# A change to a kernel

A Trainium2 kernel in raw Bass. Each change is traced through the code before it is run; then its result is given, and at the end why.

## The inputs

The reference program's inputs, by name, type and shape:

~~~text
L0_attn_x: float32 [8, 512, 128]
L0_attn_Wq: float32 [128, 128]
L0_attn_bq: float32 [128]
L0_attn_Wk: float32 [128, 128]
L0_attn_bk: float32 [128]
L0_attn_Wv: float32 [128, 128]
L0_attn_bv: float32 [128]
L0_attn_Wo: float32 [128, 128]
L0_attn_bo: float32 [128]
L0_ffn_W1: float32 [8, 128, 512]
L0_ffn_b1: float32 [8, 512]
L0_ffn_W2: float32 [8, 512, 128]
L0_ffn_b2: float32 [8, 128]
L0_ffn_Wr: float32 [128, 8]
L0_ffn_br: float32 [8]
L1_attn_Wq: float32 [128, 128]
L1_attn_Wk: float32 [128, 128]
L1_attn_Wv: float32 [128, 128]
L1_attn_Wo: float32 [128, 128]
L1_ffn_router_w: float32 [16, 128]
L1_ffn_router_b: float32 [16]
L1_ffn_w1: float32 [16, 128, 512]
L1_ffn_b1: float32 [16, 512]
L1_ffn_w2: float32 [16, 512, 128]
L1_ffn_b2: float32 [16, 128]
~~~

## The kernel

This version passes the check below. Parts that the changes do not touch are left out, as marked.

~~~python
from contextlib import ExitStack
import concourse.bass as bass
import numpy as np
from concourse import mybir
ALU = mybir.AluOpType
ACT = mybir.ActivationFunctionType
F32 = mybir.dt.float32
BF16 = mybir.dt.bfloat16
I32 = mybir.dt.int32
U32 = mybir.dt.uint32
AX_X = mybir.AxisListType.X
P = 128
D = 128
BATCHES, SEQ = 8, 512
TOKENS = BATCHES * SEQ
NT = TOKENS // P
GT = SEQ // P
NG = NT // GT
HEADS = 16
HD = D // HEADS
DFF = 512
FC = DFF // P
LN_EPS = 1e-5
ROOT_GUESS = float(0x5f3759df)
CAPACITY = -(-5 * TOKENS * 2 // (4 * 16))
E0, S0 = 8, 1
E1, S1 = 16, CAPACITY // P
MAIN, SHORT = 3, S1 - 3
MOE = [dict(E=E0, S=S0, tiles=TOKENS * 2 // (S0 * P) + E0 - 1), dict(E=E1, S=MAIN, tiles=2 * E1)]
assert CAPACITY == S1 * P and NG * E1 == P
PAIRS = 2 * TOKENS
REGION = 2 * TOKENS
PADDING = float(2 ** 20)
SPARE = MOE[0]["tiles"] * S0 * P - PAIRS
# ... lines 35 to 42 stand in the diff
PRODUCTS = PARTS * PARTS
QK_ROWS = PRODUCTS * HD
STACK = 96
M_ROW = QK_ROWS
HALF = 64
GROUPS = NG * 4
# ... lines 49 to 55 left out
LATE = 16
XCHUNKS = NG
# ... lines 58 to 63 stand in the diff
FRONTS = 4
ROOTS = NG - 2
KNOWN = 4
SOON = 25
LEAD = 4
# ... lines 69 to 78 stand in the diff
                    ("region", E1), ("spare", BLOCKS), ("segrow", NG * E0 + 1), ("segplace0", NG * E0), ("segplace1", NG * E0),
                    ("tile", 1), ("tilerow", 1), ("blockmask", D), ("headmask", HEADS),
                    ("rope_c", SEQ), ("rope_s", SEQ)]:
        out[name] = (at, n)
        at += n
    return out, at
# ... lines 85 to 117 left out
def weight_layout():
    at, out = 0, {}
# ... lines 120 to 123 left out
def build(nc, x_in, cst_in, w_in, ex0_in, ex1_in, out):
# ... lines 125 to 127 left out
    with ctx:
        def sb(name, shape, dt=F32):
            return ctx.enter_context(nc.sbuf_tensor(name, shape, dt))
        def sem(name):
            return ctx.enter_context(nc.semaphore(name))
# ... lines 133 to 136 left out
        LN = sb("LN", [P, 12, NT])
        MEAN, RSTD = LN[:, 0, :], LN[:, 1, :]
# ... lines 139 to 142 left out
        PS = ctx.enter_context(nc.psum_tensor("PS", [P, 8 * 512], F32))
        def bank(n, a=0, b=512):
            return PS[:, 512 * n + a:512 * n + b]
# ... lines 146 to 151 left out
        ident = cst("ident")
        arena = sb("arena", [P, ARENA])
# ... lines 154 to 170 left out
        cv = Carver()
# ... lines 172 to 184 left out
        SEG = cv([E0 + NG * E0 + 1])
# ... lines 186 to 188 left out
        TS = cv([1], I32)
        CNT = cv([E0], I32)
        ET0 = cv([1], I32)
        TS0 = cv([1], I32)
        FULL = cv([E0])
        TAKEN = cv([E0])
        XRB = cv([2, 2, GT, ROW])
        RKB = cv([2, GT * E0])
        shared = cv.at
        XR = cv([2, NT, ROW])
        assert cv.at == RING_AT
        WE = cv([RING, WROW])
# ... lines 201 to 206 stand in the diff
        LOWER = cv([E1, E1])
        behind = cv.at
        assert behind == BEHIND_AT
        cv = Carver()
        cv.at = shared
        QS = cv([QK_RING, 4, SEQ], BF16)
# ... lines 213 to 224 stand in the diff
        AT = cv([SEQ])
        assert cv.at == SPLIT_AT
        QF = cv([2, SEQ])
        QT = cv([2, SEQ])
        QR = cv([2, SEQ])
        QP = cv([PARTS, 2, SEQ], BF16)
        cv = Carver()
        cv.at = behind
# ... lines 233 to 244 left out
        FILL = sb("FILL", [P, S1, ROW])
        ones_bf = sb("ones_bf", [P, P], BF16)
        before_bf = sb("before_bf", [P, P], BF16)
        BUFS = [nc.dram_tensor("dispatched0", (E0 * REGION + SPARE, ROW), F32).ap(),
                nc.dram_tensor("dispatched1", (E1 * REGION, ROW), F32).ap(),
                nc.dram_tensor("dispatched2", (E1 * REGION, ROW), F32).ap()]
        YK = nc.dram_tensor("expert_out", (PAIRS + BLOCKS * P, D), F32).ap()
        QKD = nc.dram_tensor("qk_products", (BATCHES, 2, PRODUCTS, P, SEQ), BF16).ap()
        s_rows = [sem(f"rows_in{c}") for c in range(max(XCHUNKS, XRING))]
# ... lines 254 to 266 left out
        s_counts, s_tiles, s_tails = sem("counts_done"), sem("tiles_ready"), sem("tails_cleared")
        s_sum1, s_counts1, s_late = sem("last_choices_summed"), sem("late_counts_done"), sem("late_tiles_ready")
# ... lines 269 to 275 stand in the diff
        s_y, s_yc = sem("y_done"), sem("y_copied")
        s_yo = [sem(f"y_scattered{r}") for r in range(BLOCKS // S0 // PAIR)]
# ... lines 278 to 297 left out
        s_m, s_mr = sem("max_scores_done"), sem("max_done")
# ... lines 299 to 315 left out
        def ffn_of(L):
            return sum(k in (FFN0, FFN1) for k in SUBLAYERS[:L])
        FFNS = [k for k in SUBLAYERS if k in (FFN0, FFN1)]
        def moe_of(f):
            return MOE[0 if FFNS[f] == FFN0 else 1]
        def first_kind(f):
# ... lines 322 to 344 stand in the diff
            return sum(16 * size(f, tau) for tau in range(n) if sign_of(f, tau) == r)
        def shared_by(f):
            return PAIR if moe_of(f)["E"] == E0 else 1
        def sign_of(f, tau):
            return tau % out_ring(f) // shared_by(f)
        def out_ring(f):
            return BLOCKS // moe_of(f)["S"]
        def size(f, tau):
            return SHORT if moe_of(f)["E"] == E1 and tau >= E1 else moe_of(f)["S"]
# ... lines 354 to 365 left out
        def hidden_chunk(S, q):
            return bank(q, 0, S * P)
        def under_attention(L):
            return L > 0 and SUBLAYERS[L - 1] == ATTN
# ... lines 370 to 380 left out
            return min(MOE[0]["tiles"], ((b + 1) * GT * P * 2 + E0 * (S0 * P - 1)) // (S0 * P))
# ... lines 382 to 385 left out
        def begin(L):
            return early_tiles(L) if under_attention(L) else 0
        def outputs_of(L, b):
            return max(tiles_to(b), early_tiles(L) + E0 - 1 if early_tiles(L) else 0)
        def start_of(L, b):
            if b >= NG - 2:
                return MOE[0]["tiles"] + 1 + 4 * (b - NG + 2)
            if carries(L):
                return max(tiles_to(b) + 8 + b, early_tiles(L) + E0 + 6 + 4 * b)
            return max(tiles_to(b) + 12, early_tiles(L) + E0 + 10 + 4 * b)
# ... lines 396 to 399 left out
        def early_starting(L, c):
            return [b for b in range(combined_within(L)) if start_of(L, b) == c]
# ... lines 402 to 414 left out
            whole = min(moe_of(f)["tiles"], -(-n // shared_by(f)) * shared_by(f))
# ... lines 416 to 432 left out
        def _(sp):
            xs, n = x_in.rearrange("(t p) d -> p t d", p=P), NT // XCHUNKS
            for c in range(XCHUNKS):
                sp.dma_start(X[:, n * c:n * c + n, :], xs[:, n * c:n * c + n, :]).then_inc(s_rows[c], 16)
# ... lines 437 to 442 left out
            def clear_experts(buf, e, s_done):
                sp.dma_start(buf[e * REGION:e * REGION + CAPACITY, :].rearrange("(p r) c -> p r c", p=P),
# ... lines 445 to 451 stand in the diff
            sp.wait_ge(s_fill0, 1)
            for a in range(SPARE_AT, SPARE_AT + SPARE, S0 * P):
                sp.dma_start(BUFS[0][a:a + S0 * P, :].rearrange("(p r) c -> p r c", p=P),
                             FILL[:, 0:S0, :]).then_inc(s_cleared, 16)
# ... lines 456 to 458 left out
            def store_keys(b, n):
                sp.dma_start(QKD[b, 1, PARTS * n:PARTS * n + PARTS].rearrange("a r t -> r a t"),
                             QP[:, n, 1, :].unsqueeze(1).to_broadcast((P, PARTS, SEQ))).then_inc(s_qd, 16)
# ... lines 462 to 468 left out
            def load_stacks(G):
                b, g, r, z = G // 4, G % 4, G % QK_RING, G % HI_RING
                q, k = [QKD[b, w].rearrange("a (d h) t -> (a d) (h t)", h=HEADS) for w in range(2)]
                own = slice(4 * g * SEQ, 4 * (g + 1) * SEQ)
                upper = slice((4 * g + 2) * SEQ, 4 * (g + 1) * SEQ)
                if G >= HI_RING:
                    sp.wait_ge(s_m, 8 * (G - HI_RING) + 8)
                if G >= QK_RING:
                    sp.wait_ge(s_e, 16 * (G - QK_RING) + 16)
                sp.dma_start(QS[0:QK_ROWS, r].rearrange("r h t -> r (h t)"), q[:, own]).then_inc(s_st[r], 16)
                sp.dma_start(KS[0:QK_ROWS, r].rearrange("r h t -> r (h t)"), k[:, own]).then_inc(s_st[r], 16)
                sp.dma_start(QH[HALF:P, z].rearrange("r h t -> r (h t)"), q[0:HALF, upper]).then_inc(s_hi_in[z], 16)
                sp.dma_start(KH[HALF:P, z].rearrange("r h t -> r (h t)"), k[0:HALF, upper]).then_inc(s_hi_in[z], 16)
# ... lines 482 to 511 stand in the diff
                    for u in range(2):
                        sp.wait_ge(s_batch[u], 16 * 2 * GT * ((KNOWN + 1 - u) // 2))
# ... lines 514 to 528 stand in the diff
                        sp.wait_ge(s_batch[u], 16 * 2 * GT * (NG // 2))
                else:
# ... lines 531 to 542 stand in the diff
                    first_stacks()
# ... lines 544 to 552 left out
            def sixteen(L):
                f = ffn_of(L)
                T0, tiles = TILES0[f], MOE[1]["tiles"]
# ... lines 556 to 568 left out
                def rows_in(tau):
                    if tau < tiles:
                        r, S_ = tau % XRING, size(f, tau)
                        sp.dma_start(XP[:, r, 0:S_, :], buf[bass.ds(row_of(tau), S_ * P), :]
                                     .rearrange("(j p) c -> p j c", p=P)).then_inc(s_rows[r], 16)
                def expert_in(tau):
                    sp.dma_start(WE[:, tau % RING, :], ex1_in[bass.ds(expert_of(tau), 1)].rearrange("o p n -> p (o n)"))\
                      .then_inc(s_we[tau % RING], 16)
# ... lines 577 to 581 left out
                for tau in range(RING, tiles):
                    sp.wait_ge(s_yc, T0 + tau - (RING - 1))
# ... lines 584 to 588 left out
            def attention(L):
                def max_rows(G):
                    r = G % QK_RING
                    sp.wait_ge(s_nmt, G + 1)
                    rows = QS[M_ROW:M_ROW + 2, r].rearrange("o h (a t) -> o (h a) t", t=P)
                    for n in range(BLOCKS32):
                        sp.dma_start(rows[:, :, 32 * n:32 * n + 32], NMT[32 * n:32 * n + 32, :]).then_inc(s_nmi[r], 16)
# ... lines 596 to 600 left out
                for G in range(-1, GROUPS):
                    b, g = G // 4, G % 4
                    if HI_RING <= G + 3 < GROUPS:
# ... lines 604 to 606 left out
                    if 0 <= G + 1 < GROUPS:
                        max_rows(G + 1)
                    if 0 <= G < E1:
                        clear_experts(BUFS[2], G, s_cleared2)
                    if g == 0 and batch(b + 1):
# ... lines 612 to 619 stand in the diff
                elif kind == FFN1:
                    sixteen(L)
                elif kind == ATTN:
# ... lines 623 to 625 left out
        def _(pool):
            nc.gpsimd.memset(FILL[:, :, 0:D], 0.0).then_inc(s_zero, 1)
            chain = Chain(pool, s_pool_chain)
            pool.wait_ge(s_zero, 1)
            pool.memset(FILL[:, :, D:D + 1], PADDING).then_inc(s_fill0, 1)
# ... lines 631 to 636 left out
            def moe(L):
                f = ffn_of(L)
                m, T0 = moe_of(f), TILES0[ffn_of(L)]
                S, tiles = m["S"], m["tiles"]
# ... lines 641 to 647 left out
                def scatter(tau):
                    r, at = sign_of(f, tau), tau % out_ring(f) * S
                    pool.wait_ge(s_id, T0 + tau + 1)
                    pool.wait_ge(s_yc, T0 + tau + 1)
                    pool.nop(nofuse=True)
                    for s in range(at, at + size(f, tau)):
                        pool.indirect_dma_start(YK, bass.IndirectOffsetOnAxis(ap=ID[:, s:s + 1], axis=0),
                                                YS[:, s, :], None).then_inc(s_yo[r], 16)
# ... lines 656 to 750 left out
            def route_rows(L, r):
                u, t0 = r % 2, r * GT
                cols = slice(t0, t0 + GT)
                rows = XRB[:, u]
# ... lines 755 to 762 left out
                pool.tensor_copy(rows[:, 1, :, 0:D], rows[:, 0, :, 0:D]).then_inc(s_row, 1)
            def route_send(L, r, step=None):
# ... lines 765 to 774 left out
                if r == KNOWN - 1:
                    more.then_inc(s_known, 1)
                    pool.wait_ge(s_known, first_kind(f) + 1)
# ... lines 778 to 789 left out
            def send_rows(L, r, step=None):
                u, t0, n = r % 2, r * GT, NG * ffn_of(L) + r + 1
                rows = XRB[:, u]
                pool.wait_ge(s_slot, n)
                pool.wait_ge(s_row, n)
                for j in range(GT):
                    for k in range(2):
                        if step is not None:
                            pool.wait_ge(s_mr, min(2 * (step + 2 * j + k) + 8 * AHEAD, 8 * GROUPS))
                        pool.indirect_dma_start(BUFS[0], bass.IndirectOffsetOnAxis(ap=SLOT[:, k, t0 + j:t0 + j + 1], axis=0),
                                                rows[:, k, j, :], None).then_inc(s_batch[u], 16)
# ... lines 801 to 808 left out
        def _(act):
# ... lines 810 to 821 left out
            def front_single(b):
# ... lines 823 to 825 left out
                for j in range(GT):
                    t = b * GT + j
                    ins = act.activation(XS[:, b % 2, j, :], X[:, t, :], ACT.Identity,
                                         bias=LN[:, 8, t:t + 1], scale=RSTD[:, t:t + 1])
                ins.then_inc(s_l1x, 1)
            def scale_rows(b, z):
                act.wait_ge(s_fn, z + b + 1)
                for j in range(GT):
                    t = b * GT + j
                    ins = act.activation(XR[:, 0, t, 0:D], X[:, t, :], ACT.Identity,
                                         bias=LN[:, 8, t:t + 1], scale=RSTD[:, t:t + 1])
# ... lines 837 to 841 left out
            def route(L):
# ... lines 843 to 847 left out
                for b in range(NG):
                    scale_rows(b, 0)
# ... lines 850 to 863 stand in the diff
            def clear_tails(f):
                act.wait_ge(s_fill0, 1)
                act.wait_ge(s_tiles, first_kind(f) + 1)
                for e in range(E0 // 2, E0):
                    end = act.value_load(CNT[0:1, e:e + 1], min_val=e * REGION, max_val=e * REGION + TOKENS)
                    act.dma_start(BUFS[0][bass.ds(end, S0 * P), :].rearrange("(p r) c -> p r c", p=P),
                                  FILL[:, 0:S0, :]).then_inc(s_tails, 16)
            def moe(L):
                f = ffn_of(L)
                m = moe_of(f)
# ... lines 874 to 883 stand in the diff
                    act.wait_ge(s_ft, NG + b + 1)
                    act.activation(XT[:, b % 2, :], bank(7), ACT.Copy).then_inc(s_fc, 1)
                def first_rows():
                    act.wait_ge(s_d0, 1)
                    for j in range(GT):
                        ins = act.activation(XS[:, 0, j, :], X[:, j, :], ACT.Identity,
                                             bias=LN[:, 8, j:j + 1], scale=RSTD[:, j:j + 1])
# ... lines 891 to 935 left out
            def attention(L):
# ... lines 937 to 949 left out
                def ranks(r, n=7):
                    act.wait_ge(s_rank, NG * ffn_of(L + 1) + r + 1)
# ... lines 952 to 956 left out
                def last_rows():
                    rows = XRB[:, (NG - 1) % 2]
                    act.wait_ge(s_xs2, NG)
                    act.activation(rows[:, 1, :, 0:D], rows[:, 0, :, 0:D], ACT.Copy).then_inc(s_row, 1)
# ... lines 961 to 1002 left out
                for G in range(4 - EARLY, GROUPS + 1):
                    for j in range(4):
                        step(G, j)
                f, r = ffn_of(L + 1), NG - 1
                ranks(NG - 2, 2)
                out_rows(r)
                last_deviation()
# ... lines 1010 to 1015 stand in the diff
                for tau in range(4, BEGUN):
                    tile_gelus(f, tau)
            def linear(L):
                f = ffn_of(L + 1)
                def centre(rows, b, s, s_mid, n):
                    act.wait_ge(s, n)
                    for j in range(GT):
                        t = b * GT + j
                        ins = act.activation(rows[:, j, 0:D], X[:, t, :], ACT.Identity, bias=LN[:, 8, t:t + 1])
                    ins.then_inc(s_mid, 1)
                def scale(rows, b, s_mid, s_in, s_out, n):
# ... lines 1027 to 1131 left out
        def _(pe):
# ... lines 1133 to 1144 left out
            def count_first(L, out):
                pe.wait_ge(s_known, first_kind(ffn_of(L)) + 1)
# ... lines 1147 to 1183 left out
            def count_all(f, out):
                pe.wait_ge(s_sum, first_kind(f) + 1)
                pe.matmul(out.rearrange("p (a b) -> p a b", b=E0), ones_bf[:, :],
                          SUM[:, 1:NG + 1, 0:E0], start=True, stop=True).then_inc(s_counts, 1)
# ... lines 1188 to 1224 stand in the diff
                f = ffn_of(L)
                m = moe_of(f)
                E, S, tiles = m["E"], m["S"], m["tiles"]
                if L == 0:
                    route(L)
                if S == S0:
                    if not under_attention(L):
                        count_all(f, bank(6, 0, NG * E))
                    pe.wait_ge(s_tiles, first_kind(f) + 1)
# ... lines 1234 to 1238 left out
                def turn(tau):
                    tile_turn(f, tau)
# ... lines 1241 to 1291 left out
                def find(tau):
                    if E == E0 and tau < tiles:
                        find_expert(f, tau, early_tiles(L))
# ... lines 1295 to 1307 stand in the diff
                    if c < tiles:
# ... lines 1309 to 1333 left out
            def attention(L):
# ... lines 1335 to 1356 left out
                def maxima(G, j, w):
# ... lines 1358 to 1363 left out
                    pe.matmul(bank(2 * w + 1), QH[HALF:P, z, head, P * a:P * a + P], KH[HALF:P, z, head, :],
                              start=True, stop=True).then_inc(s_m, 1)
# ... lines 1366 to 1397 left out
                fr = ffn_of(L + 1)
# ... lines 1399 to 1411 left out
                def step(G, j, read):
# ... lines 1413 to 1419 left out
                    if j == 0 and G == GROUPS:
                        pe.wait_ge(s_mr, 8 * GROUPS)
# ... lines 1422 to 1426 left out
                    if j == 1 and G == GROUPS - 1:
                        pe.wait_ge(s_mr, 8 * GROUPS)
# ... lines 1429 to 1487 left out
                turn_values(GROUPS // 2 - 1)
                pe.wait_ge(s_td, GROUPS // 2)
# ... lines 1490 to 1492 left out
                pe.wait_ge(s_soon, first_kind(fr) + 1)
                find_expert(fr, 0, BEGUN)
                tile_turn(fr, 0)
                pe.wait_ge(s_od, NG)
                turn_rows(r)
                tile_turn(fr, 1)
# ... lines 1499 to 1512 stand in the diff
            def linear(L):
                f = ffn_of(L + 1)
                def turn_front(b):
# ... lines 1516 to 1520 left out
                    for j in range(GT):
                        mm = pe.transpose(bank(0, P * j, P * j + P), XS[:, b % 2, j, :], ident)
# ... lines 1523 to 1617 left out
        def _(dve):
# ... lines 1619 to 1697 left out
            def ids():
                for k in range(2):
                    dve.tensor_scalar(XR[:, k, :, D], cst("tokid"), float(k * TOKENS), None, ALU.add).then_inc(s_dve, 1)
# ... lines 1701 to 1711 left out
            def rope(b, n):
# ... lines 1713 to 1718 left out
                to, bias, turn = ((QF, "bq", rc), (QT, "bqr", rs), (QF, "bk", rc), (QT, "bkr", rs))[n]
# ... lines 1720 to 1733 left out
            def ceilings(counts, n):
                for part in (SEG[:, E0 + n:E0 + n + 1], SW[:, 1, n:n + 1]):
                    dve.memset(part, 0.0).then_inc(s_dve, 1)
# ... lines 1737 to 1747 left out
            def rows_and_experts(f, n, experts, rows, done):
# ... lines 1749 to 1760 left out
                dve.tensor_tensor(rows, SC[:, 2:3], cst("tilerow"), ALU.add).then_inc(done, 1)
            def first_table(f, counts, early):
                n = KNOWN * E0
                each = SEG[:, E0:E0 + n].rearrange("p (b e) -> p b e", e=E0)
                dve.wait_ge(s_soon_counts, first_kind(f) + 1)
# ... lines 1766 to 1779 left out
            def main_counts(f, counts, begun):
                n = NG * E0
                each = SEG[:, E0:E0 + n].rearrange("p (b e) -> p b e", e=E0)
                dve.wait_ge(s_counts, first_kind(f) + 1)
# ... lines 1784 to 1789 left out
                dve.tensor_tensor(CNT[:, :], counts[:, n - E0:n], cst("region")[:, 0:E0], ALU.add).then_inc(s_dve, 1)
# ... lines 1791 to 1798 left out
            def route(L):
                E = E0
                def stats_of(b):
                    dve.wait_ge(s_rows[b], 16)
# ... lines 1803 to 1810 left out
                dve.tensor_copy(before_bf[:, :], cst("before"))
# ... lines 1812 to 1821 left out
                for b in range(NG):
# ... lines 1823 to 1843 left out
                    if b == KNOWN:
                        first_table(0, bank(7, 0, KNOWN * E), SOON)
                dve.wait_ge(s_rope_in, 16)
                dve.wait_ge(s_wt, 16)
# ... lines 1848 to 1858 stand in the diff
                    dve.wait_ge(s_yo[r], scattered(f, r, tau) + scattered0(f, r))
# ... lines 1860 to 1867 stand in the diff
            def shares(f):
# ... lines 1869 to 1873 left out
            def even_gates(f):
                gates = shares(f)
                for k in range(2):
                    chain(dve.tensor_scalar(GATE[:, k, :], gates[k], 0.5, None, ALU.mult))
            def moe(L):
                f = ffn_of(L)
                m = moe_of(f)
                E, tiles = m["E"], m["tiles"]
# ... lines 1882 to 1884 left out
                if E == E0 and not under_attention(L):
                    main_counts(f, bank(6, 0, NG * E), early_tiles(L) > 0)
                    main_sums()
# ... lines 1888 to 1896 stand in the diff
                                                       in1=r[9 + k], op0=ALU.mult, op1=ALU.add))
# ... lines 1898 to 1905 left out
                def tile_in(tau):
                    rows_turned(f, tau)
# ... lines 1908 to 1937 left out
                def fill_stack(n):
                    stack, r = (QS, KS)[n % 2], n // 2
                    if n == 0:
# ... lines 1941 to 1952 stand in the diff
                        if front_of(b) == c - 1 and L + 1 < len(SUBLAYERS):
                            moments(b)
                    if prepares(L):
                        for b in early_starting(L, c):
# ... lines 1957 to 1965 left out
                    if c <= tiles:
                        tile_out(c - 1)
                    if prepares(L):
                        for b in early_starting(L, c):
                            gather(f, b, 1)
                            group_stats(b * GT).then_inc(s_st1, 1)
                        if 0 <= c - (FIRST - 2 * QK_RING) < 2 * QK_RING:
                            fill_stack(c - (FIRST - 2 * QK_RING))
                        if c == FIRST + 2:
# ... lines 1975 to 2018 left out
            def attention(L):
# ... lines 2020 to 2025 left out
                def maxima(G, j, w):
                    n = 2 * j + w
                    head, a = n // GT, n % GT
                    dve.wait_ge(s_m, 8 * G + n + 1)
# ... lines 2030 to 2079 left out
                def choose(r, part, bk=7):
                    n = NG * ffn_of(L + 1) + r + 1
                    if part == 0:
                        scores_in(r, E0, bank(bk, 0, GT * E0), n)
                    if part == 1:
                        if r > 0:
                            dve.wait_ge(s_slot, n - 1)
                        chosen_out(r, E0, n)
# ... lines 2088 to 2120 left out
                dve.wait_ge(s_yc, TILES0[ffn_of(L)])
# ... lines 2122 to 2125 left out
                for G in range(4 - EARLY, GROUPS + 1):
# ... lines 2127 to 2129 left out
                normalised(GROUPS // 2 - 1)
                residual(NG - 1)
# ... lines 2132 to 2155 stand in the diff
                f, E = ffn_of(L + 1), E1
                chain(dve.memset(LV[:, :, :, D:D + 1], 1.0))
# ... lines 2158 to 2208 left out
                def choose(r):
                    n = NG * f + r + 1
                    scores_in(r, E, bank(4, 0, GT * E), n)
                    chosen_out(r, E, n)
                    if r == NG - 1:
                        add_chosen(r, E, n).then_inc(s_sum1, 1)
                    else:
                        chain(add_chosen(r, E, n))
# ... lines 2217 to 2260 left out
def kernel(**inputs):
# ... lines 2262 to 2265 left out
    turned = (np.arange(D) // HD) * HD + (np.arange(D) + HD // 2) % HD
# ... lines 2267 to 2305 left out
~~~

## The check

Each version is built for the chip and then run in the instruction-level simulator with its race detector on. The run must end, and the outputs must be finite and agree with the reference within bounds. A version can fail by a data race, a semaphore race, a deadlock, NaN or inf, wrong values, a read of memory that it has not written, or a refusal by the build. The simulator fills memory that was never written with NaN and refuses most reads of bytes that still belong to an earlier tile. The race detector takes semaphore waits and drains, with what follows from them, as order. Queue order serves between TensorE's matmuls and transposes, except in the row-tile case below; on another engine it does not order a compute instruction's write after an earlier compute instruction's read, whatever the distance. It also counts as data races, when nothing orders them, two engines on one PSUM bank and 32-partition quadrant, reads included; two matmuls from different row tiles of one tiling mode into one bank and quadrant; and two Pool instructions in which different Q7 cores both read or both write the same 16 partitions, the cores being counted from each operand's start partition. A wait on an engine's compute instruction covers its earlier compute instructions. Most reads of SBUF or PSUM bytes last written under another tensor's name are refused, padding included.

## Change 1, to the kernel above

~~~diff
--- before.py
+++ after.py
@@ -35,8 +35,9 @@
 SPARE_AT = E0 * REGION - SPARE
 assert SPARE_AT >= (E0 - 1) * REGION + TOKENS + S0 * P
 ROW = D + 1
-UP, DOWN, NARROW = FC * P, FC * D, FC + D
-WROW = UP + DOWN + NARROW
+UP, DOWN = FC * P, FC * D
+STAY = DOWN + FC + D
+WROW = UP + STAY
 FFN0, ATTN, FFN1, LINATTN = range(4)
 SUBLAYERS = [FFN0, ATTN, FFN0, FFN1, LINATTN, FFN1]
 PARTS = 3
@@ -58,6 +59,8 @@
 LRANK = 192
 ROUTER = E0 + GT * E0
 RING = 4
+UPS = 6
+DEEP = 4
 XRING = 8
 PAIR = 2
 BLOCKS = 20
@@ -69,10 +72,11 @@
 BEGUN = 12
 assert SOON <= -(-(KNOWN * GT * P * 2 - E0 * (S0 * P - 1)) // (S0 * P))
 ARENA = 39740
-SPLIT_AT, RING_AT, BEHIND_AT = 35062, 12310, 26754
-PLACES = [[RING_AT + RING * UP + DOWN * n for n in range(5)] + [BEHIND_AT + DOWN * n for n in range(3)],
-          [SPLIT_AT + DOWN * n for n in range(E0)]]
-assert RING * (WROW - UP) >= 5 * DOWN
+RING_AT, BEHIND_AT, UPPER_AT, TURNED_AT, SPLIT_AT = 12310, 26754, 28630, 33494, 35062
+PLACES = [[RING_AT + UPS * UP, RING_AT + UPS * UP + STAY, BEHIND_AT, BEHIND_AT + STAY,
+           UPPER_AT + 512, UPPER_AT + 2048, TURNED_AT, TURNED_AT + STAY],
+          [SPLIT_AT + STAY * n for n in range(E0 - 1)] + [UPPER_AT]]
+assert RING * WROW >= UPS * UP + 2 * STAY
 def constant_layout():
     at, out = 0, {}
     for name, n in [("ident", P), ("before", P), ("ones", P), ("tokid", NT), ("eoff", E1),
@@ -201,6 +205,9 @@
         XP = cv([XRING, MAIN, ROW])
         XPT = cv([PAIR, MAIN * P])
         HT = cv([PAIR, FC, MAIN * P])
+        XPT0 = XPT.rearrange("p a b -> p (a b)")[:, 0:DEEP * P].rearrange("p (a b) -> p a b", a=DEEP)
+        HT0 = HT.rearrange("p a b c -> p (a b c)")[:, 0:DEEP * FC * P]\
+                .rearrange("p (a b c) -> p a b c", a=DEEP, b=FC)
         YS = cv([BLOCKS, D])
         ID = cv([BLOCKS], U32)
         KEY = cv([3, E1])
@@ -213,12 +220,14 @@
         KS = cv([QK_RING, 4, SEQ], BF16)
         PT = cv([2, 4, GT, SEQ])
         assert cv.at >= behind
+        assert cv.at == UPPER_AT
         QH = cv([HI_RING, 2, SEQ], BF16)
         KH = cv([HI_RING, 2, SEQ], BF16)
         VA = cv([V_RING * GT, 2, 4, VPAIR])
         MX = cv([2, 4, GT])
         NMB = cv([2, 4 * GT], BF16)
         NMT = cv([8 * GT], BF16)
+        assert cv.at == TURNED_AT
         OT = cv([SEQ])
         RD = cv([GT, 4, 2])
         AO = cv([GT, D])
@@ -269,7 +278,7 @@
         s_known, s_soon_counts, s_soon = sem("first_choices_summed"), sem("first_counts_done"), sem("first_tiles_ready")
         s_first = sem("first_rows_dispatched")
         s_slot, s_disp = sem("slots_ready"), sem("rows_dispatched")
-        s_we = [sem(f"expert_in{r}") for r in range(RING)]
+        s_we = [sem(f"expert_in{r}") for r in range(UPS)]
         s_stay = sem("experts_in")
         s_xpt, s_xpc = sem("tile_transposed"), sem("tile_copied")
         s_h, s_g = sem("hidden_done"), sem("gelu_done")
@@ -322,23 +331,33 @@
             return sum(k == FFN0 for k in FFNS[:f])
         TILES0 = [sum(moe_of(j)["tiles"] for j in range(f)) for f in range(len(FFNS) + 1)]
         def expert_loads(f, tau):
-            return sum(len(range(tau % RING, moe_of(j)["tiles"], RING)) for j in range(f)) + tau // RING + 1
-        def row_loads(f, tau):
-            def each(j):
-                return 2 if moe_of(j)["E"] == E0 else 1
-            before = sum(each(j) * len(range(tau % XRING, moe_of(j)["tiles"], XRING)) for j in range(f))
-            return (tau % XRING < XCHUNKS) + before + each(f) * (tau // XRING + 1)
+            r = tau % ring_of(f)
+            before = sum(len(range(r, moe_of(j)["tiles"], ring_of(j))) for j in range(f) if r < ring_of(j))
+            return before + tau // ring_of(f) + 1
+        def ring_of(f):
+            return UPS if moe_of(f)["E"] == E0 else RING
+        def back(f):
+            return DEEP if moe_of(f)["E"] == E0 else 1
+        def halves(f):
+            return DEEP if moe_of(f)["E"] == E0 else PAIR
+        def slot(f, tau):
+            return P * (tau % DEEP) if moe_of(f)["E"] == E0 else 0
+        def turned(f, tau, n):
+            return XPT0[:, tau % DEEP, 0:n] if moe_of(f)["E"] == E0 else XPT[:, tau % PAIR, 0:n]
+        def bent(f, tau):
+            return HT0[:, tau % DEEP] if moe_of(f)["E"] == E0 else HT[:, tau % PAIR]
         def stay_of(tau, soon):
             t, n = (ET0, tau) if tau < soon else (ET, tau - soon)
             return t[n:n + 1, 0:1]
-        def biases(f, tau):
-            if moe_of(f)["E"] == E1:
-                return WE[:, tau % RING, UP + DOWN:WROW]
-            return XP[:, tau % XRING, 1:3, :].rearrange("p a b -> p (a b)")[:, 0:NARROW]
         def ups(f, tau):
             if moe_of(f)["E"] == E1:
                 return WE[:, tau % RING, 0:UP]
-            return arena[:, RING_AT + UP * (tau % RING):RING_AT + UP * (tau % RING + 1)]
+            return arena[:, RING_AT + UP * (tau % UPS):RING_AT + UP * (tau % UPS + 1)]
+        def early_of(f):
+            return BEGUN if first_kind(f) else SOON
+        def row_loads(f, tau):
+            before = sum(len(range(tau % XRING, moe_of(j)["tiles"], XRING)) for j in range(f))
+            return (tau % XRING < XCHUNKS) + before + tau // XRING + 1
         def scattered0(f, r):
             return sum(scattered(j, r, moe_of(j)["tiles"]) for j in range(f))
         def scattered(f, r, n):
@@ -445,7 +464,7 @@
                              FILL[:, :, :]).then_inc(s_done, 16)
             def expert_stays(f, e):
                 at = PLACES[first_kind(f)][e]
-                sp.dma_start(arena[:, at:at + DOWN], ex0_in[e, :, UP:UP + DOWN]).then_inc(s_stay, 16)
+                sp.dma_start(arena[:, at:at + STAY], ex0_in[e, :, UP:WROW]).then_inc(s_stay, 16)
             for e in range(E0):
                 expert_stays(0, e)
             sp.wait_ge(s_zero, 1)
@@ -482,30 +501,21 @@
             def eight(L):
                 f = ffn_of(L)
                 k, T0, tiles, soon = first_kind(f), TILES0[f], MOE[0]["tiles"], early_tiles(L)
-                found = {}
                 def rows_in(tau):
-                    if tau < tiles:
-                        r = tau % XRING
-                        t, n = (TS0, tau) if tau < soon else (TS, tau - soon)
-                        row = sp.value_load(t[n:n + 1, 0:1], min_val=0, max_val=E0 * REGION - S0 * P)
-                        found[tau] = row // REGION
-                        sp.dma_start(XP[:, r, 0, :], BUFS[0][bass.ds(row, P), :]).then_inc(s_rows[r], 16)
-                        sp.dma_start(biases(f, tau), ex0_in[bass.ds(found[tau], 1), :, UP + DOWN:WROW]
-                                     .rearrange("o p n -> p (o n)")).then_inc(s_rows[r], 16)
-                def ups_in(tau):
-                    sp.dma_start(ups(f, tau), ex0_in[bass.ds(found[tau], 1), :, 0:UP].rearrange("o p n -> p (o n)"))                      .then_inc(s_we[tau % RING], 16)
-                def follow(tau, rows=True):
-                    sp.wait_ge(s_h, (T0 + tau - (RING - 1)) * FC)
-                    ups_in(tau)
-                    if rows:
-                        sp.wait_ge(s_yc, T0 + tau - RING)
-                        rows_in(tau + XRING - RING - 1)
-                def clear_tails():
-                    sp.wait_ge(s_tiles, k + 1)
-                    for e in range(E0 // 2):
-                        end = sp.value_load(CNT[0:1, e:e + 1], min_val=e * REGION, max_val=e * REGION + TOKENS)
-                        sp.dma_start(BUFS[0][bass.ds(end, S0 * P), :].rearrange("(p r) c -> p r c", p=P),
-                                     FILL[:, 0:S0, :]).then_inc(s_tails, 16)
+                    r = tau % XRING
+                    t, n = (TS0, tau) if tau < soon else (TS, tau - soon)
+                    row = sp.value_load(t[n:n + 1, 0:1], min_val=0, max_val=E0 * REGION - S0 * P)
+                    if tau >= XRING:
+                        sp.wait_ge(s_yc, T0 + tau - (XRING - 1))
+                    sp.dma_start(XP[:, r, 0, :], BUFS[0][bass.ds(row, P), :]).then_inc(s_rows[r], 16)
+                    if tau >= UPS:
+                        sp.wait_ge(s_h, (T0 + tau - (UPS - 1)) * FC)
+                    sp.dma_start(ups(f, tau), ex0_in[bass.ds(row // REGION, 1), :, 0:UP].rearrange("o p n -> p (o n)"))\
+                      .then_inc(s_we[tau % UPS], 16)
+                def clear_tail(e):
+                    end = sp.value_load(CNT[0:1, e:e + 1], min_val=e * REGION, max_val=e * REGION + TOKENS)
+                    sp.dma_start(BUFS[0][bass.ds(end, S0 * P), :].rearrange("(p r) c -> p r c", p=P),
+                                 FILL[:, 0:S0, :]).then_inc(s_tails, 16)
                 if under_attention(L):
                     sp.wait_ge(s_av, GROUPS - 1)
                     sp.wait_ge(s_soon, k + 1)
@@ -514,15 +524,12 @@
                 else:
                     sp.wait_ge(s_soon, k + 1)
                     sp.wait_ge(s_first, 16 * 2 * GT * KNOWN)
-                lead = XRING - RING - 1
-                for tau in range(RING):
+                for tau in range(soon):
                     rows_in(tau)
-                    ups_in(tau)
-                for tau in range(RING, RING + lead):
-                    rows_in(tau)
-                clear_tails()
-                for tau in range(RING, soon - lead):
-                    follow(tau)
+                    if tau == XRING:
+                        sp.wait_ge(s_tiles, k + 1)
+                    if 0 <= tau - XRING < E0 // 2:
+                        clear_tail(tau - XRING)
                 sp.wait_ge(s_tails, 16 * E0 * (k + 1))
                 if under_attention(L):
                     for u in range(2):
@@ -531,12 +538,12 @@
                     sp.wait_ge(s_disp, sent_for(L))
                 if f == 0:
                     sp.wait_ge(s_cleared, CLEARED - 16 * E1)
-                for tau in range(soon - lead, tiles):
-                    follow(tau)
+                for tau in range(soon, tiles):
+                    rows_in(tau)
                     if f == 0 and 0 <= tau - soon < E1:
                         clear_experts(BUFS[1], tau - soon, s_cleared)
                     for b in range(combined_within(L)):
-                        if start_of(L, b) == tau:
+                        if start_of(L, b) + 2 == tau:
                             wait_outputs(sp, f, outputs_of(L, b))
                             load_outputs(sp, L, b)
                 if prepares(L):
@@ -612,8 +619,11 @@
                         store(b + 1)
                     if 0 <= G - (GROUPS - 6) < 4:
                         sp.wait_ge(s_qd, STORES * NG)
-                        for e in range(2 * (G - (GROUPS - 6)), 2 * (G - (GROUPS - 6)) + 2):
+                        for e in range(2 * (G - (GROUPS - 6)), min(E0 - 1, 2 * (G - (GROUPS - 6)) + 2)):
                             expert_stays(ffn_of(L + 1), e)
+                    if G == GROUPS - 2:
+                        sp.wait_ge(s_m, 8 * GROUPS)
+                        expert_stays(ffn_of(L + 1), E0 - 1)
             for L, kind in enumerate(SUBLAYERS):
                 if kind == FFN0:
                     eight(L)
@@ -850,14 +860,20 @@
                     turned_rows(b)
                     second_rows(b, 0)
             def tile_gelus(f, tau):
-                T0, S = TILES0[f], size(f, tau)
+                T0, r, N = TILES0[f], tau % RING, size(f, tau) * P
                 func = ACT.Gelu_apprx_tanh if FFNS[f] == FFN0 else ACT.Gelu
+                if moe_of(f)["E"] == E0:
+                    stay = act.value_load(stay_of(tau, early_of(f)), min_val=0, max_val=ARENA - STAY)
                 for q in range(FC):
+                    if moe_of(f)["E"] == E0:
+                        bias = arena[:, bass.ds(stay + (DOWN + q), 1)]
+                    else:
+                        bias = WE[:, r, 2 * DFF + q:2 * DFF + q + 1]
                     act.wait_ge(s_h, tau * FC + (T0 * FC + q + 1))
-                    if q == 0 and tau >= PAIR:
-                        act.wait_ge(s_y, T0 + tau - (PAIR - 1))
-                    act.activation(HT[:, tau % PAIR, q, 0:S * P], hidden_chunk(S, q),
-                                   func, bias=biases(f, tau)[:, q:q + 1]).then_inc(s_g, 1)
+                    if q == 0 and tau >= halves(f):
+                        act.wait_ge(s_y, T0 + tau - (halves(f) - 1))
+                    act.activation(bent(f, tau)[:, q, 0:N], bank(q, slot(f, tau), slot(f, tau) + N),
+                                   func, bias=bias).then_inc(s_g, 1)
             def gap_exp(f):
                 act.wait_ge(s_gap, f + 1)
                 act.activation(R1[:, 5, :], R1[:, 4, :], ACT.Exp).then_inc(s_ex, 1)
@@ -874,10 +890,11 @@
                 S, tiles = m["S"], m["tiles"]
                 if L == 0:
                     route(L)
+                if not under_attention(L):
+                    gap_exp(f)
                 if S == S0 and not under_attention(L):
                     clear_tails(f)
-                if not under_attention(L):
-                    gap_exp(f)
+                    act.wait_ge(s_soon, first_kind(f) + 1)
                 def gelus(tau):
                     tile_gelus(f, tau)
                 def carried_rows(b):
@@ -1010,6 +1027,7 @@
                 batch_rows(r)
                 last_rows()
                 gap_exp(f)
+                act.wait_ge(s_soon, first_kind(f) + 1)
                 for tau in range(4):
                     tile_gelus(f, tau)
                 clear_tails(f)
@@ -1188,37 +1206,39 @@
             def tile_turn(f, tau):
                 T0, r, S = TILES0[f], tau % XRING, size(f, tau)
                 pe.wait_ge(s_rows[r], 16 * row_loads(f, tau))
-                if tau > 0:
-                    pe.wait_ge(s_xpc, T0 + tau)
+                if tau >= back(f):
+                    pe.wait_ge(s_xpc, T0 + tau - (back(f) - 1))
+                at = slot(f, tau)
                 for s in range(S):
-                    mm = pe.transpose(bank(4, P * s, P * s + P), XP[:, r, s, 0:D], ident)
+                    mm = pe.transpose(bank(4, at + P * s, at + P * s + P), XP[:, r, s, 0:D], ident)
                 mm.then_inc(s_xpt, 1)
             stays = {}
             def find_expert(f, tau, soon):
-                stays[f, tau] = pe.value_load(stay_of(tau, soon), min_val=0, max_val=ARENA - DOWN)
+                stays[f, tau] = pe.value_load(stay_of(tau, soon), min_val=0, max_val=ARENA - STAY)
             def downs(f, tau, q):
                 if moe_of(f)["E"] == E0:
                     return arena[:, bass.ds(stays[f, tau] + q * D, D)]
                 return WE[:, tau % RING, UP + q * D:UP + q * D + D]
             def tile_hidden(f, tau):
-                T0, r, N = TILES0[f], tau % RING, size(f, tau) * P
-                pe.wait_ge(s_we[r], 16 * expert_loads(f, tau))
+                T0, N = TILES0[f], size(f, tau) * P
+                pe.wait_ge(s_we[tau % ring_of(f)], 16 * expert_loads(f, tau))
                 if moe_of(f)["E"] == E0 and tau == 0:
                     pe.wait_ge(s_stay, 16 * E0 * (first_kind(f) + 1))
                 pe.wait_ge(s_xpc, T0 + tau + 1)
                 for q in range(FC):
-                    if tau > 0:
-                        pe.wait_ge(s_g, tau * FC + (T0 * FC + q + 1 - FC))
-                    pe.matmul(hidden_chunk(size(f, tau), q), ups(f, tau)[:, q * P:q * P + P], XPT[:, tau % PAIR, 0:N],
+                    if tau >= back(f):
+                        pe.wait_ge(s_g, (T0 + tau - back(f)) * FC + q + 1)
+                    pe.matmul(bank(q, slot(f, tau), slot(f, tau) + N), ups(f, tau)[:, q * P:q * P + P], turned(f, tau, N),
                               start=True, stop=True).then_inc(s_h, 1)
             def tile_outputs(f, tau):
                 T0 = TILES0[f]
                 pe.wait_ge(s_g, tau * FC + (T0 * FC + FC))
-                if tau > 0:
-                    pe.wait_ge(s_yc, T0 + tau)
+                if tau >= back(f):
+                    pe.wait_ge(s_yc, T0 + tau - (back(f) - 1))
+                at = slot(f, tau)
                 for s in range(size(f, tau)):
                     for q in range(FC):
-                        mm = pe.matmul(bank(6, P * s, P * s + P), HT[:, tau % PAIR, q, P * s:P * s + P],
+                        mm = pe.matmul(bank(6, at + P * s, at + P * s + P), bent(f, tau)[:, q, P * s:P * s + P],
                                        downs(f, tau, q), start=(q == 0), stop=(q == FC - 1))
                 mm.then_inc(s_y, 1)
             def moe(L):
@@ -1295,13 +1315,14 @@
                 if L == 0:
                     pe.wait_ge(s_soon, first_kind(f) + 1)
                 find(begin(L))
-                turn(begin(L))
-                turn(begin(L) + 1)
+                lead = max(1, back(f) - 1)
+                for tau in range(begin(L), begin(L) + lead + 1):
+                    turn(tau)
                 hidden(begin(L))
                 find(begin(L) + 1)
                 for c in range(begin(L) + 1, last_step(L) + 1 if carries(L) else tiles + 1):
-                    if c + 1 < tiles:
-                        turn(c + 1)
+                    if c + lead < tiles:
+                        turn(c + lead)
                     if carries(L):
                         for b in starting(L, c - 8):
                             carried_logits(b)
@@ -1499,14 +1520,16 @@
                 route_logits(r)
                 pe.wait_ge(s_xt2, NG - 1)
                 pe.wait_ge(s_rk, NG - 1)
+                tile_turn(fr, 2)
                 tile_hidden(fr, 0)
                 pe.wait_ge(s_lgc, NG * fr + NG)
                 route_ranks(r)
                 count_all(fr, bank(5, 0, NG * E0))
+                tile_turn(fr, 3)
                 for tau in range(1, BEGUN):
                     find_expert(fr, tau, BEGUN)
-                    if tau + 1 < BEGUN:
-                        tile_turn(fr, tau + 1)
+                    if tau + DEEP - 1 < BEGUN:
+                        tile_turn(fr, tau + DEEP - 1)
                     tile_hidden(fr, tau)
                     tile_outputs(fr, tau - 1)
                 tile_outputs(fr, BEGUN - 1)
@@ -1848,11 +1871,16 @@
             def rows_turned(f, tau):
                 T0, n = TILES0[f], size(f, tau) * P
                 dve.wait_ge(s_xpt, T0 + tau + 1)
-                if tau >= PAIR:
-                    dve.wait_ge(s_h, (tau - (PAIR - 1)) * FC + T0 * FC)
-                dve.tensor_copy(XPT[:, tau % PAIR, 0:n], bank(4, 0, n)).then_inc(s_xpc, 1)
+                if tau >= halves(f):
+                    dve.wait_ge(s_h, (tau - (halves(f) - 1)) * FC + T0 * FC)
+                dve.tensor_copy(turned(f, tau, n), bank(4, slot(f, tau), slot(f, tau) + n)).then_inc(s_xpc, 1)
             def outputs_out(f, tau):
-                T0, n, S = TILES0[f], tau % out_ring(f), size(f, tau)
+                T0, n, S, at = TILES0[f], tau % out_ring(f), size(f, tau), slot(f, tau)
+                if moe_of(f)["E"] == E0:
+                    stay = dve.value_load(stay_of(tau, early_of(f)), min_val=0, max_val=ARENA - STAY)
+                    bias = arena[:, bass.ds(stay + (DOWN + FC), D)]
+                else:
+                    bias = WE[:, tau % RING, WROW - D:WROW]
                 own = slice(n * moe_of(f)["S"], n * moe_of(f)["S"] + S)
                 if tau >= out_ring(f) and tau % shared_by(f) == 0:
                     r = sign_of(f, tau)
@@ -1860,8 +1888,8 @@
                 dve.tensor_tensor(ID[:, own], XP[:, tau % XRING, 0:S, D], cst("spare")[:, own],
                                   ALU.min).then_inc(s_id, 1)
                 dve.wait_ge(s_y, T0 + tau + 1)
-                dve.tensor_tensor(YS[:, own, :], bank(6, 0, S * P).rearrange("p (a b) -> p a b", a=S),
-                                  biases(f, tau)[:, FC:NARROW].unsqueeze(1).to_broadcast((P, S, D)), ALU.add)\
+                dve.tensor_tensor(YS[:, own, :], bank(6, at, at + S * P).rearrange("p (a b) -> p a b", a=S),
+                                  bias.unsqueeze(1).to_broadcast((P, S, D)), ALU.add)\
                    .then_inc(s_yc, 1)
             def score_gap(f):
                 dve.tensor_tensor(R1[:, 4, :], BEST[:, 1, :], BEST[:, 0, :], ALU.subtract).then_inc(s_gap, 1)
@@ -1888,9 +1916,7 @@
                     main_rows(f)
                 if not under_attention(L):
                     score_gap(f)
-                if E == E0 and not under_attention(L):
-                    even_gates(f)
-                elif E == E1:
+                if E == E1:
                     gates = shares(f)
                     for k in range(2):
                         chain(dve.scalar_tensor_tensor(out=r[14], in0=PICK[:, k, :], scalar=-float(REGION),
@@ -1941,12 +1967,20 @@
                         dve.wait_ge(s_first, 16 * 2 * GT * KNOWN)
                         dve.wait_ge(s_disp, sent_for(L))
                     dve.memset(stack[HALF:STACK, r], float(n % 2)).then_inc(s_fill, 1)
+                if E == E0 and not under_attention(L):
+                    dve.wait_ge(s_soon, first_kind(f) + 1)
+                    dve.wait_ge(s_tiles, first_kind(f) + 1)
+                elif E == E0:
+                    dve.wait_ge(s_tiles, first_kind(f) + 1)
                 fronts = range(FRONTS if E == E1 else 0)
-                tile_in(begin(L))
-                tile_in(begin(L) + 1)
+                lead = max(1, back(f) - 1)
+                for tau in range(begin(L), begin(L) + lead + 1):
+                    tile_in(tau)
                 for c in range(begin(L) + 1, last_step(L) + 1 if carries(L) else tiles + 1):
-                    if c + 1 < tiles:
-                        tile_in(c + 1)
+                    if c + lead < tiles:
+                        tile_in(c + lead)
+                    if L == 0 and c == 2 * DEEP:
+                        even_gates(f)
                     for b in fronts:
                         if front_of(b) == c:
                             gather(f, b, 0)
@@ -2132,24 +2166,27 @@
                 last_rows()
                 rows_turned(f, 0)
                 rows_turned(f, 1)
-                for part in range(2):
-                    choose(NG - 1, part)
+                choose(NG - 1, 0)
+                rows_turned(f, 2)
+                choose(NG - 1, 1)
                 score_gap(f)
                 add_chosen(NG - 1, E0, n).then_inc(s_sum, 1)
                 place(NG - 1, E0, bank(7, 0, GT * E0), n)
+                dve.wait_ge(s_soon, first_kind(f) + 1)
+                rows_turned(f, 3)
                 main_counts(f, bank(5, 0, NG * E0), True)
-                rows_turned(f, 2)
+                rows_turned(f, 4)
                 outputs_out(f, 0)
                 main_sums()
-                rows_turned(f, 3)
+                rows_turned(f, 5)
                 outputs_out(f, 1)
                 main_rows(f)
-                rows_turned(f, 4)
+                rows_turned(f, 6)
                 outputs_out(f, 2)
                 even_gates(f)
-                for tau in range(4, BEGUN):
-                    if tau + 1 < BEGUN:
-                        rows_turned(f, tau + 1)
+                for tau in range(DEEP, BEGUN):
+                    if tau + DEEP - 1 < BEGUN:
+                        rows_turned(f, tau + DEEP - 1)
                     outputs_out(f, tau - 1)
                 outputs_out(f, BEGUN - 1)
             def linear(L):
~~~

### Trace

1. The hunks, in order.
   - Layout: NARROW goes and STAY = DOWN+FC+D. UPS = 6 and DEEP = 4 are new. PLACES is rewritten, with UPPER_AT and TURNED_AT asserted.
   - XPT0 and HT0 are views on XPT and HT. `s_we` grows to UPS semaphores.
   - Helpers: `ring_of`, `back`, `halves`, `slot`, `turned`, `bent`, `early_of`; `expert_loads` and `row_loads` are rewritten.
   - SP: `expert_stays` loads STAY columns. `eight` is restructured around one `rows_in`. The last stay is loaded at G == GROUPS-2.
   - ACT and DVE take biases from the arena by `value_load`, with waits on `s_soon` and `s_tiles`.
   - PE: `tile_turn`, `tile_hidden` and `tile_outputs` use `slot` and `back`, touching banks 0-3, 4 and 6. The lead grows from 1 to 3.
   - DVE: `rows_turned` and `outputs_out` read slots of banks 4 and 6; `even_gates` moves; the tail of attention is reordered.

2. Layout numbers. UP = 512, DOWN = 512, STAY = 512+4+128 = 644, WROW = 1156. The assert asks 4*1156 = 4624 >= 6*512+2*644 = 4360, which holds. XR takes 2*32*129 = 8256 columns below 12310, so `shared` = 4054. The asserts fit QS and KS of 4096 each with QK_RING 4, then PT of 16384, giving 12246+16384 = 28630 = UPPER_AT. PLACES[1] ends at 35062+7*644 = 39570, under ARENA, and its largest start, 38926, is under ARENA-STAY = 39096. Nothing here stops the build.

3. Do the new places collide? PLACES[0] puts two experts at UPPER_AT+512..1156 and UPPER_AT+2048..2692, inside QH and KH. The asserts fit HI_RING = 3, so slot 0 of QH is +0..512 and slot 0 of KH is +1536..2048; both are missed, while slots 1 and 2 are touched. Whether `load_stacks` fills those slots before the last tile of sublayer 0 is read is in lines left out. No verdict rests on it.
   For PLACES[1], expert 7 lands on QH columns 0..644. Its load follows `sp.wait_ge(s_m, 8 * GROUPS)`. `load_stacks` itself frees QH on `s_m`, so that wait covers QH's readers. `max_rows(GROUPS - 1)` has already run on SP and needed `s_nmt` for the last group, so no new cycle is visible.

4. Semaphore counts. For f = 0, `s_we[tau % 6]` needs tau//6+1 loads. For f = 2 and r < 4, `before` adds len(range(r, 71, 6)) twice, as SP issues. `row_loads` now counts one load per tile, matching the bias loads removed from `rows_in`. `s_stay` totals 8 loads per kind: `min(E0 - 1, ...)` gives experts 0 to 6 and the added line gives 7. ACT's bias read follows `s_h`, and PE's first hidden matmul waited on `s_stay`, so those bytes have landed. The counts agree.

5. Do the SBUF rings hold? XPT0[tau%4] is rewritten after `s_h` reaches (T0+tau-3)*FC, which means tile tau-4's hidden matmuls are done. HT0[tau%4] is rewritten after `s_y` >= T0+tau-3. The up slot tau%6 is reloaded after `s_h` >= (T0+tau-5)*FC, covering tile tau-6. XP's slot is reloaded after `s_yc` >= T0+tau-7, covering tile tau-8. Each SBUF reuse is closed by its own wait.

6. PSUM bank 4: may PE transpose one tile while DVE copies another? `slot` is P*(tau % DEEP) for E0, so tiles 0, 1, 2, 3 sit at columns 0, 128, 256 and 384. Each column is 4 bytes, so the four slots together are 2048 bytes: exactly one 2 KiB bank. The slots are different addresses in one bank, on the same 128 partitions and hence the same four quadrants.
   The deleted wait was `if tau > 0: pe.wait_ge(s_xpc, T0 + tau)`: tile tau-1 had to be copied out before PE wrote the bank. The new one is `if tau >= back(f): pe.wait_ge(s_xpc, T0 + tau - (back(f) - 1))`.

7. First trips by hand, L = 0, T0 = 0, begin = 0, lead = 3. PE runs turn(0), turn(1), turn(2), turn(3).
   - turn(0) waits on `s_rows[0]`, writes bank 4 columns 0..128, and increments `s_xpt` to 1.
   - turn(1) waits on `s_rows[1]` only, since 1 < 4, and writes columns 128..256.
   - DVE's `rows_turned(0, 0)` waits for `s_xpt` >= 1, then runs `dve.tensor_copy(turned(f, tau, n), bank(4, slot(f, tau), slot(f, tau) + n))`, a read of bank 4 columns 0..128.

   Is there an order between that copy and turn(1)? DVE asks only for `s_xpt` >= 1, so it need not wait for turn(1). PE does not look at `s_xpc` until turn(4). `s_rows[1]` is a DMA load that SP issues without waiting for that copy. Neither direction is ordered.

8. A middle trip, tau = 20. turn(20) waits for `s_xpc` >= 17, so tiles 0 to 16 are copied. DVE may be copying tile 17, 18 or 19 from bank 4 while PE writes slot 0 of it. The pair stays open.

9. Does a disjoint slot make this safe? The Trainium skill's PSUM page says the opposite: a TensorE write beside a VectorE read in one bank and 32-partition quadrant collides even at disjoint columns, and guarding must go by bank and quadrant rather than address. The check states the same for its race detector, reads included. So disjoint columns do not close the question; the accesses of step 7 are a data race.

10. Banks 0-3 and 6, the same question. `tile_hidden` writes bank q at its slot and waits `s_g` only for tile tau-4, via `pe.wait_ge(s_g, (T0 + tau - back(f)) * FC + q + 1)`. Tile 1's first hidden matmul therefore has no `s_g` wait, while ACT's gelu of tile 0 reads bank 0 columns 0..128. PE's next matmul for tile 1 writes bank 0 columns 128..256. In the c = 1 trip, turn(4) before hidden(1) waits for `s_xpc` >= 1, which says nothing about ACT. `tile_outputs` on bank 6 waits `s_yc` for tau-4 while DVE adds out of bank 6 for tau-1. Both are further conflicts of the same kind.

11. Could a hang come earlier? In sublayer 0, SP's rows_in(8) needs `s_yc` >= 1, and tile 0 needs only loads already issued; its table wait on `s_tiles` follows DVE's own table work, done before the tile loop. In sublayer 2, rows_turned(4) needs tile 0's hidden matmuls, and PE runs tile_turn(4) before tile_hidden(1) with `s_xpc` >= T0+1 already reachable. rows_turned(6) needs tile 2's hidden, issued before tile_turn(6). No cycle shows in the printed lines.

12. Weighing. Possible trouble in QH and KH depends on lines left out and comes later. The bank 4 pair is met at the very first tiles of sublayer 0, with no semaphore between transpose 1 and copy 0 on any schedule, and banks 0-3 and 6 repeat it. The forecast is a data race reported as a PSUM bank conflict, first between PE's transposes and DVE's copy on bank 4.

Verdict before the run: it fails with a data race (chance of passing: 4 in 100).

### Result

The version failed with a data race.

~~~text
PsumBankConflict: PSUM bank conflict (core 0): DVE READ(PS) and the earlier PE WRITE(PS) both use PSUM bank 4, partitions 0-31, and nothing orders them: the earlier instruction is PE instruction #110 and engine DVE is only synchronized with PE instructions through #107.
Prior Instruction I-16910 :  PE Matmult wait:S[rows_in3]>=32 out=[dt.float32@PS_set+2432:[[4096, 128], [1, 128]]] in=[dt.float32@CST_set:[[1831, 128], [1, 128]], dt.float32@arena_set+18095:[[39740, 128], [1, 128]]] start_tensor_calc=True stop_tensor_calc=True is_transpose=True tile_size=(128, 128) tile_position=(0, 0)  update:S[tile_transposed]++1
Current Instruction I-29695 : DVE TensorCopy wait:S[tile_transposed]>=1 out=[dt.float32@arena_set+20030:[[39740, 128], [1, 128]]] in=[dt.float32@PS_set+2048:[[4096, 128], [1, 128]]]  update:S[tile_copied]++1
~~~

## Trying a fix

Steps 6 and 7 found this: PE #110, waiting on `rows_in3`, is transpose 3 at PS+2432 (column 384 of bank 4), while DVE copies tile 0 from PS+2048. Step 10 names the same slip in banks 0-3 and 6. All three waits need PSUM distance one, set by `back`; `halves` can keep the SBUF depth and lead.

~~~diff
--- before.py
+++ after.py
@@ -338,5 +338,5 @@
             return UPS if moe_of(f)["E"] == E0 else RING
         def back(f):
-            return DEEP if moe_of(f)["E"] == E0 else 1
+            return 1
         def halves(f):
             return DEEP if moe_of(f)["E"] == E0 else PAIR
@@ -1316,5 +1316,5 @@
                     pe.wait_ge(s_soon, first_kind(f) + 1)
                 find(begin(L))
-                lead = max(1, back(f) - 1)
+                lead = halves(f) - 1
                 for tau in range(begin(L), begin(L) + lead + 1):
                     turn(tau)
@@ -1974,5 +1974,5 @@
                     dve.wait_ge(s_tiles, first_kind(f) + 1)
                 fronts = range(FRONTS if E == E1 else 0)
-                lead = max(1, back(f) - 1)
+                lead = halves(f) - 1
                 for tau in range(begin(L), begin(L) + lead + 1):
                     tile_in(tau)
~~~

With `back` at 1, each transpose, hidden matmul and output matmul waits until its bank's previous tile was read. `halves` keeps four SBUF slots and a lead of three; copies 0 to 3 need no hidden matmul, and copy 4 needs only tile 0's, issued before transpose 4. The reordered tail of attention shows no cycle either. The risk is a second fault hidden so far: arena places over QH and KH, or left-out waits. That keeps the odds moderate. Chance of passing: 70 in 100.

The patched version passed the check.

The patched version passed, so the run bears out the cause. It was not run on a chip. The patch cures the fault in banks 0-3, 4 and 6. It gives up several tiles in flight per bank; `slot` stays but no longer buys overlap. SBUF depth and the lead of three remain. The forecast's "each" misses tile 0 of a sublayer: `if tau >= back(f)` skips its wait. Banks 0-3 and 6 were not tested alone.

## Why change 1 failed

The rule is the check's, and the Trainium skill's PSUM page states it too: guard by bank and quadrant, not by address. That page measures the hardware error for TensorE writes beside a VectorE access at disjoint columns, with wrong data read, so on a chip the results are at risk whenever the two overlap in time.

The starting kernel was protected by `if tau > 0: pe.wait_ge(s_xpc, T0 + tau)` and the matching one-tile waits on `s_g` and `s_yc`.

The trace in hindsight. The forecast was right. Steps 6, 7 and 9 decided it. The trace named transpose 1 against copy 0; the message reports transpose 3 against copy 0, the same missing order.

Step 7 is false in "PE does not look at `s_xpc` until turn(4)": `hidden(begin(L))` comes before that turn, and `tile_hidden` for tile 0 waits for `s_xpc` >= 1. It follows turns 0 to 3, so the race stands.

Step 10's conflicts on banks 0-3 and 6 were not reached by the first run. The patched version has neither, since its `s_g` and `s_yc` waits again name tile tau-1. Step 3's doubt about QH and KH rested on left-out lines; the patched version keeps PLACES as the change wrote it and passed, so the check found no fault there.

To carry over. When a PSUM buffer is split into slots so that several tiles can be in flight, convert each slot to bank and quadrant: slots inside one 2 KiB bank that share a 32-partition quadrant still need an order between the accesses of any two engines, reads and writes alike. Here the one-tile waits give it.
